# A change to a kernel

A Trainium2 kernel in raw Bass. Each change is traced through the code before it is run; then its result is given, and at the end why.

## The inputs

From the reference program:

~~~python
kernel_name = 'mk_sandwich_d1_jaxref_r8_2a0493'
~~~

The reference program's inputs, by name, type and shape:

~~~text
L0_attn_x: float32 [4, 512, 256]
L0_attn_Wq: float32 [2048, 256]
L0_attn_Wkv: float32 [256, 256]
L0_attn_Wkvh: float32 [32, 256]
L0_attn_Wg: float32 [32, 256]
L0_attn_Wout: float32 [256, 2048]
L0_ffn_router: float32 [256, 8]
L0_ffn_w_up_gate: float32 [8, 256, 352]
L0_ffn_w_down: float32 [8, 176, 256]
L0_ffn_shared_w_up_gate: float32 [256, 1408]
L0_ffn_shared_w_down: float32 [704, 256]
~~~

## The kernel

This version passes the check below. Parts that the changes do not touch are left out, as marked.

~~~python
from contextlib import ExitStack
import numpy as np
import concourse.bass as bass
from concourse import mybir
F32 = mybir.dt.float32
F32R = mybir.dt.float32r
BF16 = mybir.dt.bfloat16
U32 = mybir.dt.uint32
ALU = mybir.AluOpType
ACT = mybir.ActivationFunctionType
AX = mybir.AxisListType
P = 128
EPS = 1e-5
NT = 4
ROW_AT = [0, 128, 384, 768]
COL_AT = [0, 512, 896, 1152]
PACKED = 1280
S_BANKS = [[3], [2, 0], [1]]
PT_BANKS = [[0], [1, 3], [2]]
def s_slot(nt):
    return {3: (0, 0), 2: (1, 0), 0: (1, 384), 1: (2, 0)}[nt]
def pt_slot(mt):
    return {0: (0, 0), 1: (1, 0), 3: (1, 384), 2: (0, 0)}[mt]
def decoder_layer(nc, x, wq, w0, wout, cos_t, sin_t, ident, causal, before, iota8,
                  router, w_up, w_dn, sw_up, sw_dn, out, dims):
    B, SEQ, H, D, E, NE, NS, CAP, HID, SHID = dims
# ... lines 27 to 30 left out
    UNITS = H * B
    H2 = HID - P
    UPW = 3 * P - (P - 64 - H2)
    SCALE = float(1.0 / np.sqrt(D))
# ... lines 35 to 57 left out
    inv_dram = nc.dram_tensor("inverse_sums", [UNITS, SEQ], F32).ap()
# ... lines 59 to 62 left out
    with ExitStack() as ctx:
        def sem(name):
            return ctx.enter_context(nc.semaphore(name))
        ps = [ctx.enter_context(nc.psum_tensor(f"ps{i}", [P, 512], F32)) for i in range(8)]
        ps_qo = ps[0]
        ps_s = [ps[1], ps[2], ps[3]]
        ps_pt = [ps[4], ps[5]]
        ps_acc = [ps[6], ps[7]]
        slab0 = -(-nc.sbuf_base // 32) * 32
        KB = 1024
        SLAB = 207 * KB
        ctx.enter_context(nc.sbuf_tensor("slab", [P, SLAB // 4], F32))
        def place(name, at, shape, dt=F32):
            return nc.alloc_sbuf_tensor_at(name, [P] + list(shape), dt, offset=slab0 + at)
        X_AT, XT_HI, XT_LO, Y_AT = 0, 16 * KB, 32 * KB, 48 * KB
        R1 = 64 * KB
        R2 = R1 + 40 * KB
        PT_AT = R2 + 72 * KB
# ... lines 81 to 94 left out
        q_sw = place("q_sw", Y_AT, [SEQ])
        q_cos = place("q_cos", Y_AT + 2 * KB, [SEQ])
        kh_row = place("kh_row", Y_AT + 4 * KB, [2, SEQ])
        q_hi = place("q_hi", Y_AT + 8 * KB, [2, SEQ], F32R)
        k_hi = place("k_hi", Y_AT + 12 * KB, [2, SEQ], F32R)
        PLAIN = 2
        q_rot = place("q_rot", Y_AT + 8 * KB, [PLAIN, SEQ])
        kh = place("kh", Y_AT + 12 * KB, [PLAIN, SEQ])
# ... lines 103 to 111 left out
        k_lo = place("k_lo", R2 + 44 * KB, [2, SEQ], F32R)
# ... lines 113 to 117 left out
        pt = place("pt", PT_AT, [2, PACKED])
        rope_sb = place("rope_sb", ROPE, [2 * SEQ])
        cos_sb, sin_sb = rope_sb[:, 0:SEQ], rope_sb[:, SEQ:2 * SEQ]
# ... lines 121 to 126 left out
        k_sw = place("k_sw", R2 + 42 * KB, [SEQ])
# ... lines 128 to 153 left out
        def split_view(n, at=0):
# ... lines 155 to 158 left out
        at = R2
# ... lines 160 to 169 left out
        at = R2 + 32 * KB
# ... lines 171 to 189 left out
        vcol = small("vcol", [TPB, B * H])
# ... lines 191 to 207 left out
        id_in, rope_in, consts_in, w0_in = sem("id_in"), sem("rope_in"), sem("consts_in"), sem("w0_in")
# ... lines 209 to 213 left out
        dve_c = sem("dve_c")
        w0_hi_ready, w0_split, rt_hi_ready, consts_made = (
            sem("w0_hi_ready"), sem("w0_split"), sem("rt_hi_ready"), sem("consts_made"))
# ... lines 217 to 236 stand in the diff
        var2_ready, rstd2_ready, std2_ready, shift_ready = (
            sem("var2_ready"), sem("rstd2_ready"), sem("std2_ready"), sem("shift_ready"))
        xn2_ready, out_normed = sem("xn2_ready"), sem("out_normed")
# ... lines 240 to 264 left out
        def head(i):
            return i % H
        def batch(i):
            return i // H
# ... lines 269 to 283 left out
        def xg_src(bank):
            return ps[2][:, 0:EO * P].rearrange("p (o n) -> p o n", o=EO) if bank == 2 else ps[bank][:]
# ... lines 286 to 289 left out
        GATE_BANK, KEY_BANK, VALUE_BANK = [2, 4, 5, 6], [1, 5, 6, 7], [7, 6, 7, 6]
# ... lines 291 to 308 left out
        def scatters_of(b, i):
            at = [route_step(b) + n for n in SCATTER_AT]
            return [m for m in range(2 * TPB) if at[m] == i or (i == UNITS and at[m] >= UNITS)]
        LOGIT_BANK = [None, None, 4, 6]
        TOKEN_AT = [(3, SPARE_AT), (3, SPARE_AT), (6, 0), (7, 0)]
# ... lines 314 to 335 left out
        def _(sp):
# ... lines 337 to 351 left out
                                     wout[d * WCH:(d + 1) * WCH].rearrange("h d e -> d h e")).then_inc(wo_in[d], 16)
            sp.wait_ge(hc_ready, 1)
# ... lines 354 to 361 stand in the diff
            def spread_inverse(i):
                sp.wait_ge(inv_ready, i + 1)
# ... lines 364 to 372 left out
            def load_shared(part):
                for n, a, at, p_, a2, at2, w in RUNS:
                    if p_ == part:
                        wide, wide2 = min(P, SHID - a * P), SHW[part][a2]
                        src = sw_up[n][:, :, 2 * P * a:2 * P * a + 2 * wide].rearrange("p o (k w) -> p o k w", k=2)
                        dst = sw_raw[part][:, :, 2 * P * a2:2 * P * a2 + 2 * wide2].rearrange("p o (k w) -> p o k w", k=2)
                        for o in range(EO):
                            sp.dma_start(dst[:, o, :, at2:at2 + w], src[:, o, :, at:at + w]).then_inc(sw_in, 16)
# ... lines 381 to 385 left out
            for i in range(UNITS):
# ... lines 387 to 392 left out
                if i + 5 < UNITS:
# ... lines 394 to 400 left out
                if i + 2 < UNITS:
                    spread_inverse(i + 2)
            sp.wait_ge(proj_psum, UNITS)
# ... lines 404 to 449 left out
        def _(act):
            act.dma_start(x_sb[:, 2:TPB, :], x_v[0, :, 2:TPB, :]).then_inc(x_in_rest, 16)
# ... lines 452 to 458 stand in the diff
            def normalize_x(b):
                act.wait_ge(xshift_ready, b)
                if b >= 2:
                    act.wait_ge(xt_psum, (b - 1) * EO)
                for t in range(TPB):
                    g = b * TPB + t
                    act.activation(xn[:, b % 2, t, :], x_sb[:, g, :], ACT.Identity, scale=rstd[:, g:g + 1],
                                   bias=shift[:, g:g + 1]).then_inc(xn_ready, 1)
            def head_of(b):
                for o in range(EO):
                    act.wait_ge(xt_psum, b * EO + o + 1)
                    act.copy(xt_hi[:, o, tok(b)], ps[TURN_BANKS[b][o]][:]).then_inc(xt_hi_ready, 1)
            def gates_of(b):
                act.wait_ge(gate_psum, b + 1)
                rows, src = slice(2 * H * b, 2 * H * (b + 1)), ps[GATE_BANK[b]]
                if b:
                    act.copy(kvh_t[rows, :], src[0:2 * H, :])
                    act.copy(f_t[rows, :], src[2 * H:4 * H, :]).then_inc(gate_copied, 1)
                else:
                    act.activation(f_t[rows, :], src[2 * H:4 * H, :], ACT.Sigmoid).then_inc(gate_copied, 1)
            def sigmoids():
# ... lines 480 to 491 stand in the diff
            def head_of_wq(h0, h1):
                act.wait_ge(wq_in[h0 // WCH], 16)
                act.copy(wq_hi[:, h0:h1, :, :].rearrange("p h o d -> p (h o d)"),
                         wq_raw[:, h0:h1, :].rearrange("p h n -> p (h n)")).then_inc(wq_hi_ready, 1)
# ... lines 496 to 507 stand in the diff
                    act.wait_ge(max_ready, 3 * i + (k + 1))
                    if i >= 2:
                        act.wait_ge(pt_psum, 3 * (i - 1))
                    for nt in tiles:
                        bank, at = s_slot(nt)
                        w = P * (nt + 1)
                        ins = act.activation(prob[:, i % 2, ROW_AT[nt]:ROW_AT[nt] + w], ps_s[bank][:, at:at + w], ACT.Exp,
                                             scale=-1.0, bias=neg_max[:, i % 2, nt:nt + 1], accum_out=row_sum[:, i % 2, nt:nt + 1])
                    ins.then_inc(exp_ready, 1)
            def first_turned(i):
                act.wait_ge(pt_psum, 3 * i + 1)
                if i >= 2:
                    act.wait_ge(o_psum, i - 1)
# ... lines 521 to 526 stand in the diff
                    act.wait_ge(s_psum, 3 * (i - 1))
                act.copy(k_hi[:, i % 2, :], kh_row[:, i % 2, :]).then_inc(kh_hi_ready, 1)
            def head_of_queries(i):
                act.wait_ge(q_sum_ready, i + 1 - PLAIN)
                if i >= 2:
                    act.wait_ge(s_psum, 3 * (i - 1))
                act.copy(q_hi[:, i % 2, :], q_sw[:]).then_inc(q_hi_ready, 1)
            def head_of_output(i):
# ... lines 535 to 537 left out
                act.copy(o_hi[:, i % 2, :], o_t[:]).then_inc(o_hi_ready, 1)
            def x_normed(b, tiles=range(TPB)):
                act.wait_ge(shift_ready, b + 1)
                if b == 0:
                    act.wait_ge(kh_scaled, 2 * H - PLAIN)
                elif b == 1:
                    act.wait_ge(rows_known, 1)
                    act.wait_ge(o_psum, 2 * H)
                else:
                    act.wait_ge(q_psum, UNITS)
                for t in tiles:
                    g = b * TPB + t
                    act.activation(xn2_tile(g), x_sb[:, g, :], ACT.Identity, scale=rstd[:, g:g + 1],
                                   bias=shift[:, g:g + 1]).then_inc(xn2_ready, 1)
            def head_of_quarter(b, n):
# ... lines 553 to 555 left out
                act.copy(xt_hi[:, o, at:at + 2 * P], ps_s[SPARE][:, SPARE_AT:SPARE_AT + 2 * P]).then_inc(xt_hi_ready, 1)
            def half_of_logits(b, half):
                act.wait_ge(logit_psum, 2 * b + half + 1)
                act.wait_ge(o_psum, H * (b + 2))
                act.copy(logit_rows[b][0:32, half * 2 * P:(half + 1) * 2 * P], ps_s[SPARE][0:32, SPARE_AT:SPARE_AT + 2 * P]) \
                    .then_inc(logit_copied, 1)
            def turned_head(b):
                for o in range(EO):
                    act.wait_ge(xt_psum, halves(b, o + 1))
                    act.copy(xt_hi[:, o, tok(b)], ps[turn_bank(b, o)][:]).then_inc(xt_hi_ready, 1)
# ... lines 566 to 570 left out
            def logits_copied(g):
                act.wait_ge(logit_psum, logit_parts(g))
                act.copy(logit_rows[g][0:32, :], ps[LOGIT_BANK[g]][0:32, :]).then_inc(logit_copied, 1)
            def factors_as_columns(k):
                act.wait_ge(vcol_psum, k + 1)
                if k:
                    src = ps[5][:].rearrange("p (m b c) -> p m b c", m=TPB, b=B)[:, :, 1:, H:]
                    act.copy(vcol[:, :, H:].rearrange("p m (b h) -> p m b h", b=B - 1), src).then_inc(vcol_ready, 1)
                else:
                    src = ps[6][:, 0:TPB * 2 * H].rearrange("p (m c) -> p m c", m=TPB)[:, :, H:]
                    act.copy(vcol[:, :, 0:H], src).then_inc(vcol_ready, 1)
# ... lines 582 to 584 left out
            act.copy(w0_hi[:], w0_raw[:]).then_inc(w0_hi_ready, 1)
            head_of_wq(0, WCH)
            head_of(0)
# ... lines 588 to 610 stand in the diff
            head_of(3)
            for h in range(WO_FIRST):
# ... lines 613 to 626 stand in the diff
                if i + 3 < UNITS:
                    head_of_keys(i + 3)
                if wq_head(i) is not None:
                    head_of_wq(wq_head(i), wq_head(i) + 1)
                if i == UNITS - 1:
# ... lines 632 to 635 left out
                if i + 2 < UNITS:
                    exps(i + 2, [0])
                if i + 3 < UNITS:
# ... lines 639 to 641 left out
                if i + 2 < UNITS:
                    exps(i + 2, [1, 2])
                if i == UNITS - 2:
                    x_normed(ROUTED)
                head_of_output(i)
                for b, n in routes(i):
                    if 0 <= n < 4:
                        head_of_quarter(b, n)
                    elif 4 <= n < 6:
                        half_of_logits(b, n - 4)
            def first_sum(j):
                for half in range(2):
                    act.wait_ge(sy_psum, 2 * j + half + 1)
                    t = j * TPB + 2 * half
                    act.copy(y_sb[:, t:t + 2, :].rearrange("p t e -> p (t e)"), ps[6 + half][:]).then_inc(sy_taken, 1)
# ... lines 657 to 670 left out
            def expert_head(e):
                for k, (bank, dst) in enumerate(XG_BANKS):
                    act.wait_ge(xg_psum, 3 * e + (k + 1))
                    act.copy(xg_dst(xg_hi, dst), xg_src(bank)).then_inc(xg_hi_ready, 1)
            def expert_steps(e0, last):
                for r in range(2):
# ... lines 677 to 687 left out
                    for k, (t0, n) in enumerate(YO_BANKS):
                        act.wait_ge(yo_psum, 3 * e + (k + 1))
                        act.copy(yo[:, t0:t0 + n, :], ps[6 + k % 2][:, 0:n * E]).then_inc(yo_ready, 1)
            def down_head(e, r):
                act.wait_ge(dn_in[r], 8 * (e - r) + 16)
                act.copy(dn_hi, dn_sb[:, r, 0, :])
                act.copy(dn2_both[0:LO, :], dn_sb[0:LO, r, 1, :])
                act.copy(dn2_both[LO:LO + H2, :], dn_sb[0:H2, r, 1, :]).then_inc(dn_hi_ready, 1)
# ... lines 696 to 701 left out
            for n, (t0, t1) in enumerate(LAST_LN):
# ... lines 703 to 707 left out
                for t in range(t0, t1):
                    act.activation(y_sb[:, t, :], y_sb[:, t, :], ACT.Identity, scale=rstd[:, t:t + 1],
                                   bias=out_shift[:, t:t + 1]).then_inc(out_normed, 1)
        @block.tensor
        def _(pe):
            pe.wait_ge(id_in, 16)
            def turn_x(b):
# ... lines 715 to 718 left out
                if b == 3:
                    pe.wait_ge(k_cos_ready, 3)
# ... lines 721 to 729 left out
            def gates(b):
                pe.wait_ge(w0_split, 1)
                pe.wait_ge(xt_lo_ready, (b + 1) * EO)
                if b == 2:
                    pe.wait_ge(k_cos_ready, 2)
                project_rows(ps[GATE_BANK[b]][:], slice(2 * P, 3 * P), b).then_inc(gate_psum, 1)
            def keys(b):
# ... lines 737 to 739 left out
                project_rows(ps[KEY_BANK[b]][:], slice(0, P), b).then_inc(k_psum, 1)
# ... lines 741 to 748 left out
            def turn_factors(k):
                pe.wait_ge(hc_ready, k + 1)
                bank, n = (5, 2 * H * B) if k else (6, 2 * H)
                if not k:
                    pe.wait_ge(v_ready, 2)
                for mt in range(TPB):
                    ins = pe.transpose(ps[bank][:, mt * n:(mt + 1) * n], hc_t[0:n, mt * P:(mt + 1) * P], id_f[0:n, 0:n])
# ... lines 756 to 762 stand in the diff
                if i < H:
                    pe.wait_ge(wq_ready, wq_part(i) + 1)
                h, b = head(i), batch(i)
                three_pass(pe, ps_qo[:], lambda o: wq_hi[:, h, o, :], lambda o: wq_lo[:, h, o, :],
# ... lines 767 to 773 stand in the diff
                    if i:
                        pe.wait_ge(exp_ready, 3 * (i - 1) + (k + 1))
                    for nt in tiles:
                        bank, at = s_slot(nt)
                        w = P * (nt + 1)
                        qs = slice(nt * P, (nt + 1) * P)
                        passes = ((q_rot, kh),) if i < PLAIN else ((q_hi, k_hi), (q_hi, k_lo), (q_lo, k_hi))
                        for j, (q_, k_) in enumerate(passes):
                            ins = pe.matmul(ps_s[bank][:, at:at + w], q_[:, r, qs], k_[:, r, 0:w],
                                            start=(nt == tiles[0] and j == 0),
                                            stop=(nt == tiles[-1] and j == len(passes) - 1))
                    ins.then_inc(s_psum, 1)
            def turn_probs(i, groups):
# ... lines 787 to 795 stand in the diff
                        pe.wait_ge(pt_first_ready, i + 1)
                    for mt in PT_BANKS[k]:
                        bank, at = pt_slot(mt)
                        for nt in range(mt, NT):
                            src = ROW_AT[nt] + mt * P
                            dst = at + (nt - mt) * P
                            ins = pe.transpose(ps_pt[bank][:, dst:dst + P], prob[:, i % 2, src:src + P], id_f[:])
# ... lines 803 to 815 stand in the diff
                                        start=(mt == 0), stop=(mt == PT_BANKS[-1][-1]))
                ins.then_inc(o_psum, 1)
            def gather_output(i):
                h, b, r = head(i), batch(i), i % 2
# ... lines 820 to 832 left out
            def turn(b):
                pe.wait_ge(xn2_ready, (b + 1) * TPB)
                if b == ROUTED:
                    pe.wait_ge(exp_ready, 3 * UNITS)
# ... lines 837 to 853 left out
            def spare_free(i):
                for b, n in routes(i):
                    if 0 < n <= 4:
                        pe.wait_ge(xt_lo_ready, quarters(b, n))
                    elif 4 < n <= 6:
                        pe.wait_ge(logit_copied, 2 * b + n - 4)
                    elif n == TURN_LOGITS + 1:
                        pe.wait_ge(token_taken, b + 1)
                    elif n == POSITIONS + 1:
                        pe.wait_ge(pos_taken, b + 1)
            def route_piece(i):
                spare_free(i)
                for b, n in routes(i):
                    if 0 <= n < 10 and i + 2 < UNITS:
# ... lines 868 to 870 left out
                    elif 4 <= n < 6:
                        half_of_logits(b, n - 4)
                    elif n == TURN_LOGITS:
                        turn_logits(b)
                    elif n == POSITIONS:
# ... lines 876 to 880 left out
            def turn_logits(g):
                pe.wait_ge(logit_copied, logit_parts(g))
                bank, at = TOKEN_AT[g]
                for t in range(TPB):
                    ins = pe.transpose(ps[bank][:, at + t * 32:at + (t + 1) * 32], logit_rows[g][0:32, t * P:(t + 1) * P],
# ... lines 886 to 902 left out
            pe.wait_ge(k_cos_ready, 1)
# ... lines 904 to 920 left out
            for i in range(UNITS):
                if i:
                    turn_probs(i, [0, 1])
                if i + 2 < UNITS:
# ... lines 925 to 927 left out
                if i + 2 < UNITS:
                    scores(i + 2, [2])
                if i == UNITS - 1:
# ... lines 931 to 934 left out
                if i == 1:
                    pe.wait_ge(v_ready, B)
                    pe.wait_ge(k_cos_ready, B)
                if i:
                    gather_output(i - 1)
                if i + 4 < UNITS:
                    queries(i + 4)
            gather_output(UNITS - 1)
# ... lines 943 to 1050 left out
        def _(dve):
# ... lines 1052 to 1063 left out
            def stats_of_x(b):
# ... lines 1065 to 1073 left out
                if b:
                    done(ins)
                    dve.tensor_scalar(neg_mean[:, ts], mv[:, ts, 0], -1.0, None, ALU.mult)
# ... lines 1077 to 1079 left out
            def normalize_first():
                dve.wait_ge(std_ready, 1)
                done(dve.reciprocal(rstd[:, 0:TPB], std[:, 0:TPB]))
                for t in range(TPB):
                    dve.tensor_scalar(xn[:, 0, t, :], x_sb[:, t, :], mv[:, t, 0:1], rstd[:, t:t + 1],
                                      ALU.subtract, ALU.mult).then_inc(xn_ready, 1)
            def rest_of(b):
                for o in range(EO):
# ... lines 1088 to 1097 stand in the diff
                n = 2 * H * B if k else 2 * H
                dve.wait_ge(f_ready, 1) if k else dve.wait_ge(gate_copied, 1)
                dve.memset(fcum_t[0:n, 0:1], 1.0)
                done(dve.tensor_tensor_scan(fcum_t[0:n, 1:SEQ], f_t[0:n, 0:SEQ - 1], ones_t[0:n, 0:SEQ - 1], 1.0,
                                            ALU.mult, ALU.mult))
            def scaled_gates(k):
                n = 2 * H * B if k else 2 * H
                done(dve.tensor_tensor(kvh_t[0:n, :], kvh_t[0:n, :] if k else ps[GATE_BANK[0]][0:n, :], fcum_t[0:n, :], ALU.mult))
            def sums_of_gates(k):
                n = 2 * H * B if k else 2 * H
                if k:
# ... lines 1109 to 1116 stand in the diff
                    dve.wait_ge(s_psum, 3 * i + (k + 1))
                    for nt in S_BANKS[k]:
                        bank, at = s_slot(nt)
                        s_ = ps_s[bank][:, at:at + P * (nt + 1)]
                        ins = dve.tensor_tensor_reduce(s_, s_, causal_row[:, (NT - 1 - nt) * P:], 1.0, BIG, ALU.add, ALU.min,
# ... lines 1122 to 1142 stand in the diff
                if i:
                    dve.wait_ge(o_lo_ready, i)
                dve.tensor_tensor(o_t[:], ps_qo[:], inv_row[:, i % 2, :], ALU.mult).then_inc(o_ready, 1)
# ... lines 1146 to 1152 left out
            def rest_of_wo(h):
                dve.wait_ge(wo_hi_ready, h + 1)
                dve.tensor_tensor(wo_lo[:, h, :], wo_raw[:, h, :], wo_hi[:, h, :].bitcast(F32), ALU.subtract) \
# ... lines 1156 to 1160 left out
            def tile_stats(t0, t1, src):
                for t in range(t0, t1):
                    ins = dve.bn_stats(stats[:, t, :], src(t))
# ... lines 1164 to 1175 left out
            def normalize_y(b, t):
                dve.wait_ge(rstd2_ready, 2 * b + 1)
                g = b * TPB + t
                dve.tensor_scalar(y_tile(b, t), y_tile(b, t), mv[:, g, 0:1], rstd[:, g:g + 1],
                                  ALU.subtract, ALU.mult).then_inc(y_n_ready, 1)
# ... lines 1181 to 1183 left out
            def shift_of(ts, shift):
                dve.scalar_tensor_tensor(shift[:, ts], mv[:, ts, 0], -1.0, rstd[:, ts], ALU.mult, ALU.mult) \
# ... lines 1186 to 1189 left out
            def rest_of_turned(b):
                for o in range(EO):
                    dve.wait_ge(xt_hi_ready, halves(b, o + 1))
                    dve.tensor_tensor(xt_lo[:, o, tok(b)], ps[turn_bank(b, o)][:], xt_hi[:, o, tok(b)].bitcast(F32),
                                      ALU.subtract).then_inc(xt_lo_ready, 1)
            def split_shared(n):
# ... lines 1196 to 1199 left out
                dve.tensor_tensor(sw_lo, sw_raw[n], sw_hi.bitcast(F32), ALU.subtract).then_inc(sw_split, 1)
            def first_scaled_keys(i):
                dve.wait_ge(kh_row_in[i], 16)
                dve.wait_ge(kt_ready, 1)
                dve.tensor_tensor(kh[:, i, :], kt[:, tok(0)], kh_row[:, i, :], ALU.mult).then_inc(kh_ready, 1)
            def rest_of_quarter(b, n):
# ... lines 1206 to 1208 left out
                dve.tensor_tensor(xt_lo[:, o, at:at + 2 * P], ps_s[SPARE][:, SPARE_AT:SPARE_AT + 2 * P],
                                  xt_hi[:, o, at:at + 2 * P].bitcast(F32), ALU.subtract).then_inc(xt_lo_ready, 1)
            def best_experts(g):
                logit, top, top_at = tables[g][0:3]
                dve.wait_ge(token_psum, g + 1)
                bank, at = TOKEN_AT[g]
                turned = ps[bank][:, at:at + TPB * 32].rearrange("p (t c) -> p t c", t=TPB)
# ... lines 1216 to 1223 left out
            def choose(g):
                logit, top, top_at, top_f, oh = tables[g][0:5]
                ins = dve.tensor_tensor(gap[:, group_tiles(g)], top[:, :, 1], top[:, :, 0], ALU.subtract)
# ... lines 1227 to 1234 left out
                ins = dve.tensor_tensor_scan(counts[g][:].rearrange("p e t -> p (e t)"),
                                             same_expert[:].rearrange("p e t -> p (e t)"),
                                             chosen[g][:].rearrange("p e t -> p (e t)"), 0.0, ALU.mult, ALU.add)
# ... lines 1238 to 1242 left out
            def find_slots(g):
# ... lines 1244 to 1249 left out
                for k in range(2):
                    ins = dve.tensor_tensor(pos_oh[:, k, :, :], oh[:, k, :, :], pos_sb[:], ALU.mult)
# ... lines 1252 to 1254 left out
                dve.scalar_tensor_tensor(slot[:], expert_of, float(CAP), pos[:, :, ts], ALU.mult, ALU.add)
                done(dve.tensor_scalar(keep[:, :, ts], pos[:, :, ts], float(CAP), None, ALU.is_lt))
                done(dve.scalar_tensor_tensor(slot_in[:], keep[:, :, ts], -SKIP, slot[:], ALU.mult, ALU.add))
                dve.tensor_scalar(at_in[:, :, ts], slot_in[:], SKIP, None, ALU.add).then_inc(slots_ready, 1)
                done(dve.tensor_scalar(pos[:, :, ts], pos[:, :, ts], float(CAP - 1), None, ALU.min))
                dve.scalar_tensor_tensor(at_out[:, :, ts], expert_of, float(CAP), pos[:, :, ts], ALU.mult, ALU.add) \
                    .then_inc(rows_known, 1)
            stats_of_x(0)
            normalize_first()
# ... lines 1264 to 1288 stand in the diff
            for h in range(WO_FIRST):
                rest_of_wo(h)
            for i in range(UNITS):
# ... lines 1292 to 1297 left out
                if i + 1 < UNITS:
# ... lines 1299 to 1313 left out
                for b, n in routes(i):
                    if 1 <= n < 5:
                        rest_of_quarter(b, n - 1)
                    elif n == TURN_LOGITS + 1:
                        if b:
                            dve.wait_ge(kh_scaled, 3 * H - PLAIN)
                        best_experts(b)
                    elif n == TURN_LOGITS + 2:
                        choose(b)
                    elif n == POSITIONS + 1:
                        find_slots(b)
# ... lines 1325 to 1346 stand in the diff
                for i in tiles:
                    w, n = SHW[j // B][i], SHG[j // B][i]
# ... lines 1349 to 1351 left out
                    dve.tensor_tensor(s_hid[0:w, j % 2, i, :], s_sg[0:w, i, :], ups, ALU.mult).then_inc(s_hid_ready, 1)
# ... lines 1353 to 1389 left out
            done(dve.tensor_tensor(cw[:, 1, :], cw[:, 0, :], egap[:], ALU.mult))
            done(dve.tensor_tensor(cw[:], cw[:], keep[:], ALU.mult))
            def expert_rest(e):
                for k, (bank, o) in enumerate(XG_BANKS):
                    dve.wait_ge(xg_hi_ready, 3 * e + (k + 1))
                    dve.tensor_tensor(xg_dst(xg_lo, o), xg_src(bank), xg_dst(xg_hi, o).bitcast(F32),
                                      ALU.subtract).then_inc(xg_ready, 1)
            def expert_steps(e0, last):
                for r in range(2):
                    e = e0 + r
                    for c in range(2):
# ... lines 1401 to 1404 left out
                        dve.tensor_tensor(hid[:, c, :], sg[:, c, :], ps[4][:, 0:HC], ALU.mult).then_inc(gu_free, 1)
# ... lines 1406 to 1408 left out
                        dve.tensor_tensor(hid_lo[:, cs], hid[:, c, :], hid_hi[:, cs].bitcast(F32),
                                          ALU.subtract).then_inc(hid_ready, 1)
                        dve.wait_ge(silu_ready, 2 * m + 2)
                        dve.tensor_tensor(hid2[0:H2, c, :], sg2[0:H2, c, :], ps[5][64:64 + H2, 0:HC],
                                          ALU.mult).then_inc(gu_free, 1)
# ... lines 1414 to 1416 left out
                        dve.tensor_tensor(hid2_both[LO:LO + H2, cs], hid2[0:H2, c, :],
                                          hid2_both[0:H2, cs].bitcast(F32), ALU.subtract).then_inc(hid_ready, 1)
# ... lines 1419 to 1429 left out
            def routed_sum(pair):
                for k in range(2):
                    for t in range(2 * pair, 2 * pair + 2):
# ... lines 1433 to 1436 left out
                        dve.scalar_tensor_tensor(y_sb[:, t, :], got[:, g % GR, :], cw[:, k, t:t + 1], y_sb[:, t, :],
                                                 ALU.mult, ALU.add).then_inc(got_used, 1)
# ... lines 1439 to 1472 left out
        def _(pool):
# ... lines 1474 to 1476 left out
            pool.tensor_tensor(w0_lo[:], w0_raw[:], w0_hi[:].bitcast(F32), ALU.subtract).then_inc(w0_split, 1)
            def rest_of_wq(h0, h1):
                pool.wait_ge(wq_hi_ready, wq_part(h0) + 1)
                hs = slice(h0, h1)
                pool.tensor_tensor(wq_lo[:, hs, :, :].rearrange("p h o d -> p (h o d)"),
                                   wq_raw[:, hs, :].rearrange("p h n -> p (h n)"),
                                   wq_hi[:, hs, :, :].bitcast(F32).rearrange("p h o d -> p (h o d)"),
                                   ALU.subtract).then_inc(wq_ready, 1)
            def inverse_std(b):
# ... lines 1486 to 1489 left out
                pool.tensor_tensor(shift[:, ts], neg_mean[:, ts], rstd[:, ts], ALU.mult).then_inc(xshift_ready, 1)
            def constants():
# ... lines 1492 to 1494 left out
                pool.wait_ge(rt_hi_ready, 1)
                pool.tensor_tensor(rt_lo[:], rt_raw[:], rt_hi[:].bitcast(F32), ALU.subtract)
# ... lines 1497 to 1510 stand in the diff
                if i < PLAIN:
                    pool.tensor_tensor(q_rot[:, i, :], q_cos[:], q_sw[:], ALU.add).then_inc(q_ready, 1)
                else:
                    pool.tensor_tensor(q_sw[:], q_cos[:], q_sw[:], ALU.add).then_inc(q_sum_ready, 1)
            def rest_of_queries(i):
# ... lines 1516 to 1521 stand in the diff
                    .then_inc(kh_scaled, 1)
            def rest_of_output(i):
                pool.wait_ge(o_hi_ready, i + 1)
                pool.tensor_tensor(o_lo[:, i % 2, :], o_t[:], o_hi[:, i % 2, :].bitcast(F32), ALU.subtract) \
# ... lines 1526 to 1544 left out
                    if m == 0 and b == 0:
                        pool.wait_ge(slots_cleared, 8 * 16)
                    scatter(b, m)
# ... lines 1548 to 1565 stand in the diff
            for i in range(UNITS):
                if i:
# ... lines 1568 to 1578 stand in the diff
                        inverse_std2(b, n // 9)
                    if n == 5 or n == 7:
                        add_y(b, n // 7)
                for b in range(ROUTED):
                    scatters(b, i)
                if i + 3 < UNITS:
# ... lines 1585 to 1587 left out
            rest_of_output(UNITS - 1)
            for b in range(ROUTED):
                scatters(b, UNITS)
# ... lines 1591 to 1597 left out
            def split_up(e, r, first):
# ... lines 1599 to 1604 left out
                pool.tensor_tensor(lo, up_raw[:, r, :, :], hi.bitcast(F32), ALU.subtract).then_inc(up_ready, 1)
            def rest_of_down(e, r):
                pool.wait_ge(dn_hi_ready, e + 1)
                pool.tensor_tensor(dn_lo, dn_sb[:, r, 0, :], dn_hi.bitcast(F32), ALU.subtract)
                pool.tensor_tensor(dn2_lo[0:H2, :], dn_sb[0:H2, r, 1, :], dn2_both[0:H2, :].bitcast(F32),
                                   ALU.subtract).then_inc(dn_ready, 1)
# ... lines 1611 to 1631 left out
def kernel(**inputs):
# ... lines 1633 to 1639 left out
    B, SEQ, E = x.shape
    D = wkv.shape[0] // 2
    H = wq.shape[0] // D
# ... lines 1643 to 1670 left out
    arrays = {
# ... lines 1672 to 1676 left out
        "sin_t": _np.concatenate([-sin, sin]).astype(f32),
# ... lines 1678 to 1694 left out
~~~

## The check

Each version is built for the chip and then run in the instruction-level simulator with its race detector on. The run must end, and the outputs must be finite and agree with the reference within bounds. A version can fail by a data race, a semaphore race, a deadlock, NaN or inf, wrong values, a read of memory that it has not written, or a refusal by the build. The simulator fills memory that was never written with NaN and refuses most reads of bytes that still belong to an earlier tile. The race detector takes semaphore waits and drains, with what follows from them, as order. Queue order serves between TensorE's matmuls and transposes, except in the row-tile case below; on another engine it does not order a compute instruction's write after an earlier compute instruction's read, whatever the distance. It also counts as data races, when nothing orders them, two engines on one PSUM bank and 32-partition quadrant, reads included; two matmuls from different row tiles of one tiling mode into one bank and quadrant; and two Pool instructions in which different Q7 cores both read or both write the same 16 partitions, the cores being counted from each operand's start partition. A wait on an engine's compute instruction covers its earlier compute instructions. Most reads of SBUF or PSUM bytes last written under another tensor's name are refused, padding included.

## Change 1, to the kernel above

~~~diff
--- before.py
+++ after.py
@@ -217,20 +217,22 @@
         var_ready, std_ready, xn_ready = sem("var_ready"), sem("std_ready"), sem("xn_ready")
         rstd_ready, xshift_ready = sem("rstd_ready"), sem("xshift_ready")
         xt_psum, xt_hi_ready, xt_lo_ready = sem("xt_psum"), sem("xt_hi_ready"), sem("xt_lo_ready")
-        k_psum, k_swapped, k_cos_ready, k_sin_ready, kt_ready = (
-            sem("k_psum"), sem("k_swapped"), sem("k_cos_ready"), sem("k_sin_ready"), sem("kt_ready"))
+        k_psum, k_cos_ready, k_sin_ready, kt_ready = (
+            sem("k_psum"), sem("k_cos_ready"), sem("k_sin_ready"), sem("kt_ready"))
         gate_psum, gate_copied, v_psum = sem("gate_psum"), sem("gate_copied"), sem("v_psum")
         v_ready = sem("v_ready")
         f_ready, hc_ready, vcol_psum, vcol_ready = sem("f_ready"), sem("hc_ready"), sem("vcol_psum"), sem("vcol_ready")
         wq_hi_ready, wq_ready, wo_hi_ready, wo_ready = (
             sem("wq_hi_ready"), sem("wq_ready"), sem("wo_hi_ready"), sem("wo_ready"))
-        q_psum, q_swapped, q_cos_ready, q_sin_ready, q_sum_ready, q_hi_ready, q_ready = (
-            sem("q_psum"), sem("q_swapped"), sem("q_cos_ready"), sem("q_sin_ready"), sem("q_sum_ready"),
+        q_psum, q_cos_ready, q_sin_ready, q_sum_ready, q_hi_ready, q_ready = (
+            sem("q_psum"), sem("q_cos_ready"), sem("q_sin_ready"), sem("q_sum_ready"),
             sem("q_hi_ready"), sem("q_ready"))
-        kh_scaled, kh_hi_ready, kh_ready = sem("kh_scaled"), sem("kh_hi_ready"), sem("kh_ready")
+        kh_scaled, kh_hi_ready, kh_ready, k_lo_ready = (
+            sem("kh_scaled"), sem("kh_hi_ready"), sem("kh_ready"), sem("k_lo_ready"))
         s_psum, max_ready, exp_ready, inv_ready = sem("s_psum"), sem("max_ready"), sem("exp_ready"), sem("inv_ready")
         inv_stored, inv_row_in = ([sem(f"{n}{r}") for r in range(2)] for n in ("inv_stored", "inv_row_in"))
-        pt_psum, pt_first_ready, pt_rest_ready = sem("pt_psum"), sem("pt_first_ready"), sem("pt_rest_ready")
+        pt_psum, pt_first_ready, pt_second_ready, pt_rest_ready = (
+            sem("pt_psum"), sem("pt_first_ready"), sem("pt_second_ready"), sem("pt_rest_ready"))
         o_psum, o_ready, o_hi_ready, o_lo_ready = sem("o_psum"), sem("o_ready"), sem("o_hi_ready"), sem("o_lo_ready")
         proj_psum, y_taken = sem("proj_psum"), sem("y_taken")
         y_n_ready, x2_ready = sem("y_n_ready"), sem("x2_ready")
@@ -354,8 +356,10 @@
             sp.dma_start(kvh_dram[0:2 * H, :], hc_t[0:2 * H, :]).then_inc(kvh_stored, 16)
             sp.wait_ge(kvh_stored, 16)
             def load_kh_row(i):
-                if i >= 2:
+                if 2 <= i < 2 + PLAIN:
                     sp.wait_ge(kh_ready, i - 1)
+                elif i >= 2 + PLAIN:
+                    sp.wait_ge(k_lo_ready, i - 1 - PLAIN)
                 row = batch(i) * 2 * H + head(i)
                 sp.dma_start(kh_row[:, i % 2, :], kvh_dram[row:row + 1, :].to_broadcast([P, SEQ])) \
                     .then_inc(kh_row_in[i % 2], 16)
@@ -452,7 +456,8 @@
             act.dma_start(wq_raw[:, 0:WCH, :].rearrange("p h (o d) -> p h o d", o=EO),
                           wq[0:WCH].rearrange("h p o d -> p h o d")).then_inc(wq_in[0], 16)
             act.dma_start(cos_sb, cos_t).then_inc(rope_in, 16)
-            act.dma_start(sin_sb, sin_t).then_inc(rope_in, 16)
+            act.dma_start(sin_sb[0:64, :], sin_t[64:P, :]).then_inc(rope_in, 16)
+            act.dma_start(sin_sb[64:P, :], sin_t[0:64, :]).then_inc(rope_in, 16)
             def std_of_first():
                 act.wait_ge(var_ready, 1)
                 act.activation(std[:, 0:TPB], mv[:, 0:TPB, 1], ACT.Sqrt, bias=eps_sb[:, 0:1]).then_inc(std_ready, 1)
@@ -480,12 +485,6 @@
                 act.wait_ge(gate_copied, B)
                 act.wait_ge(hc_ready, 1)
                 act.activation(f_t, f_t, ACT.Sigmoid).then_inc(f_ready, 1)
-            def swapped_keys(b):
-                act.wait_ge(k_psum, b + 1)
-                if b:
-                    act.wait_ge(kt_ready, b)
-                act.mul(k_sw[0:64, :], ps[KEY_BANK[b]][64:128, :], -SCALE)
-                act.mul(k_sw[64:128, :], ps[KEY_BANK[b]][0:64, :], -SCALE).then_inc(k_swapped, 1)
             def values_of(b):
                 act.wait_ge(v_psum, b + 1)
                 act.copy(vp[:, b * TPB:(b + 1) * TPB, :], ps[VALUE_BANK[b]][:]).then_inc(v_ready, 1)
@@ -496,12 +495,6 @@
             def head_of_wo(h):
                 act.wait_ge(wo_in[h // WCH], 16)
                 act.copy(wo_hi[:, h, :], wo_raw[:, h, :]).then_inc(wo_hi_ready, 1)
-            def swap_q(i):
-                act.wait_ge(q_psum, i + 1)
-                if i:
-                    act.wait_ge(q_ready, i)
-                act.copy(q_sw[0:64, :], ps_qo[64:128, :])
-                act.copy(q_sw[64:128, :], ps_qo[0:64, :]).then_inc(q_swapped, 1)
             def exps(i, groups=range(3)):
                 for k in groups:
                     tiles = S_BANKS[k]
@@ -521,6 +514,15 @@
                 col = batch(i) * H + head(i)
                 act.activation(pt[:, i % 2, COL_AT[0]:COL_AT[0] + SEQ], ps_pt[0][:], ACT.Copy,
                                scale=vcol[:, 0, col:col + 1]).then_inc(pt_first_ready, 1)
+            def second_turned(i):
+                col = batch(i) * H + head(i)
+                act.wait_ge(pt_psum, 3 * i + 2)
+                for mt in PT_BANKS[1]:
+                    bank, at = pt_slot(mt)
+                    w = SEQ - mt * P
+                    ins = act.activation(pt[:, i % 2, COL_AT[mt]:COL_AT[mt] + w], ps_pt[bank][:, at:at + w], ACT.Copy,
+                                         scale=vcol[:, mt, col:col + 1])
+                ins.then_inc(pt_second_ready, 1)
             def head_of_keys(i):
                 act.wait_ge(kh_scaled, i + 1 - PLAIN)
                 if i >= 2:
@@ -588,23 +590,17 @@
             gates_of(0)
             act.activation(neg_max[:, 0, 1:2], eps_sb[:, 0:1], ACT.Exp)
             normalize_x(1)
-            swapped_keys(0)
             head_of(1)
             values_of(0)
-            swap_q(0)
             gates_of(1)
             normalize_x(2)
-            swapped_keys(1)
             values_of(1)
-            swap_q(1)
             factors_as_columns(0)
             head_of(2)
             head_of_wq(WCH, 2 * WCH)
             exps(0)
-            swap_q(2)
             normalize_x(3)
             gates_of(2)
-            swapped_keys(2)
             head_of_keys(2)
             head_of_queries(2)
             values_of(2)
@@ -613,14 +609,12 @@
                 head_of_wo(h)
             exps(1)
             for i in range(UNITS):
-                if i + 3 < UNITS:
-                    swap_q(i + 3)
                 first_turned(i)
+                second_turned(i)
                 if i and wo_head(i - 1) is not None:
                     head_of_wo(wo_head(i - 1))
                 if i == 0:
                     gates_of(B - 1)
-                    swapped_keys(B - 1)
                     values_of(B - 1)
                 if i == 2:
                     sigmoids()
@@ -756,7 +750,7 @@
                 ins.then_inc(vcol_psum, 1)
             def queries(i):
                 if i:
-                    pe.wait_ge(q_swapped, i)
+                    pe.wait_ge(q_sin_ready, i)
                     pe.wait_ge(q_cos_ready, i)
                 if i >= 4:
                     pe.wait_ge(o_ready, i - 3)
@@ -767,7 +761,7 @@
                            lambda o: xt_hi[:, o, tok(b)], lambda o: xt_lo[:, o, tok(b)]).then_inc(q_psum, 1)
             def scores(i, groups=range(3)):
                 pe.wait_ge(q_ready, i + 1)
-                pe.wait_ge(kh_ready, i + 1)
+                pe.wait_ge(kh_ready, i + 1) if i < PLAIN else pe.wait_ge(k_lo_ready, i + 1 - PLAIN)
                 r = i % 2
                 for k in groups:
                     tiles = S_BANKS[k]
@@ -787,9 +781,9 @@
                 pe.wait_ge(exp_ready, 3 * i + 3)
                 for k in groups:
                     if k == 0 and i:
-                        pe.wait_ge(pt_rest_ready, 2 * i)
+                        pe.wait_ge(pt_rest_ready, i)
                     if k == 1 and i:
-                        pe.wait_ge(pt_rest_ready, 2 * i - 1)
+                        pe.wait_ge(pt_second_ready, i)
                     if k == 1 and i == FACTOR_STEP + 1:
                         pe.wait_ge(vcol_ready, 2)
                     if k == 2:
@@ -803,13 +797,13 @@
                     ins.then_inc(pt_psum, 1)
             def weigh_values(i):
                 n = min(i + 4, UNITS)
-                pe.wait_ge(q_swapped, n)
+                pe.wait_ge(q_sin_ready, n)
                 pe.wait_ge(q_cos_ready, n)
                 if i:
                     pe.wait_ge(o_ready, i)
                 b = batch(i)
                 for k, tiles in enumerate(PT_BANKS):
-                    pe.wait_ge(pt_rest_ready, 2 * i + k) if k else pe.wait_ge(pt_first_ready, i + 1)
+                    pe.wait_ge((pt_first_ready, pt_second_ready, pt_rest_ready)[k], i + 1)
                     for mt in tiles:
                         cols = slice(COL_AT[mt], COL_AT[mt] + SEQ - mt * P)
                         ins = pe.matmul(ps_qo[:, mt * P:SEQ], vp[:, b * TPB + mt, :], pt[:, i % 2, cols],
@@ -1088,10 +1082,14 @@
                     dve.wait_ge(xt_hi_ready, b * EO + o + 1)
                     dve.tensor_tensor(xt_lo[:, o, tok(b)], ps[TURN_BANKS[b][o]][:],
                                       xt_hi[:, o, tok(b)].bitcast(F32), ALU.subtract).then_inc(xt_lo_ready, 1)
-            def cos_of_keys(b):
+            def rope_products_of_keys(b):
                 if b:
                     dve.wait_ge(kt_ready, b)
-                dve.wait_ge(k_swapped, b + 1)
+                dve.wait_ge(k_psum, b + 1)
+                src = ps[KEY_BANK[b]]
+                dve.scalar_tensor_tensor(k_sw[0:64, :], src[64:P, :], -SCALE, sin_sb[64:P, :], ALU.mult, ALU.mult)
+                dve.scalar_tensor_tensor(k_sw[64:P, :], src[0:64, :], -SCALE, sin_sb[0:64, :], ALU.mult, ALU.mult) \
+                    .then_inc(k_sin_ready, 1)
                 dve.scalar_tensor_tensor(k_cos[:], ps[KEY_BANK[b]][:], -SCALE, cos_sb, ALU.mult, ALU.mult) \
                     .then_inc(k_cos_ready, 1)
             def products_of_gates(k):
@@ -1109,8 +1107,12 @@
                     dve.wait_ge(vcol_ready, 1)
                     dve.wait_ge(kvh_stored, 16)
                 dve.tensor_tensor_scan(hc_t[0:n, :], ones_t[0:n, :], kvh_t[0:n, :], 0.0, ALU.mult, ALU.add).then_inc(hc_ready, 1)
-            def cos_q(i):
-                dve.wait_ge(q_swapped, i + 1)
+            def rope_products(i):
+                dve.wait_ge(q_psum, i + 1)
+                if i:
+                    dve.wait_ge(q_ready, i)
+                dve.tensor_tensor(q_sw[0:64, :], ps_qo[64:P, :], sin_sb[64:P, :], ALU.mult)
+                dve.tensor_tensor(q_sw[64:P, :], ps_qo[0:64, :], sin_sb[0:64, :], ALU.mult).then_inc(q_sin_ready, 1)
                 dve.tensor_tensor(q_cos[:], ps_qo[:], cos_sb, ALU.mult).then_inc(q_cos_ready, 1)
             def maxima(i, groups=range(3)):
                 for k in groups:
@@ -1122,21 +1124,14 @@
                                                        neg_max[:, i % 2, nt:nt + 1])
                     ins.then_inc(max_ready, 1)
             def rest_turned(i):
-                col = batch(i) * H + head(i)
+                mt, col = PT_BANKS[2][0], batch(i) * H + head(i)
                 if i >= 2:
                     dve.wait_ge(o_psum, i - 1)
-                for k in (1, 2):
-                    dve.wait_ge(pt_psum, 3 * i + (k + 1))
-                    for mt in PT_BANKS[k]:
-                        bank, at = pt_slot(mt)
-                        w = SEQ - mt * P
-                        ins = dve.tensor_scalar(pt[:, i % 2, COL_AT[mt]:COL_AT[mt] + w], ps_pt[bank][:, at:at + w],
-                                                vcol[:, mt, col:col + 1], None, ALU.mult)
-                    ins.then_inc(pt_rest_ready, 1)
-            def rest_of_keys(i):
-                dve.wait_ge(kh_hi_ready, i + 1 - PLAIN)
-                dve.tensor_tensor(k_lo[:, i % 2, :], kh_row[:, i % 2, :], k_hi[:, i % 2, :].bitcast(F32), ALU.subtract) \
-                    .then_inc(kh_ready, 1)
+                dve.wait_ge(pt_psum, 3 * i + 3)
+                bank, at = pt_slot(mt)
+                w = SEQ - mt * P
+                dve.tensor_scalar(pt[:, i % 2, COL_AT[mt]:COL_AT[mt] + w], ps_pt[bank][:, at:at + w],
+                                  vcol[:, mt, col:col + 1], None, ALU.mult).then_inc(pt_rest_ready, 1)
             def divide_output(i):
                 dve.wait_ge(o_psum, i + 1)
                 dve.wait_ge(inv_row_in[i % 2], 16 * (i // 2 + 1))
@@ -1264,25 +1259,24 @@
             rest_of(0)
             stats_of_x(1)
             products_of_gates(0)
-            dve.wait_ge(rope_in, 32)
+            dve.wait_ge(rope_in, 48)
             scaled_gates(0)
             sums_of_gates(0)
-            cos_of_keys(0)
+            rope_products_of_keys(0)
             rest_of(1)
-            cos_q(0)
+            rope_products(0)
             stats_of_x(2)
             first_scaled_keys(0)
-            cos_of_keys(1)
+            rope_products_of_keys(1)
             stats_of_x(3)
             dve.wait_ge(consts_made, 1)
             maxima(0)
-            cos_q(1)
+            rope_products(1)
             first_scaled_keys(1)
             rest_of(2)
-            cos_q(2)
-            cos_of_keys(2)
+            rope_products(2)
+            rope_products_of_keys(2)
             inverses(0)
-            rest_of_keys(2)
             maxima(1)
             rest_of(3)
             dve.wait_ge(vcol_ready, 1)
@@ -1325,22 +1319,22 @@
                 if i > 1 and wo_head(i - 2) is not None:
                     rest_of_wo(wo_head(i - 2))
                 if i + 3 < UNITS:
-                    cos_q(i + 3)
+                    rope_products(i + 3)
+                if i == 0:
+                    rope_products_of_keys(B - 1)
+                if i + 2 < UNITS:
+                    maxima(i + 2, [0])
                 rest_turned(i)
-                if i == 0:
-                    cos_of_keys(B - 1)
                 if i + 2 < UNITS:
-                    maxima(i + 2)
+                    maxima(i + 2, [1, 2])
                 if i == UNITS - 1:
                     rest_of_turned(ROUTED)
                 divide_output(i)
                 if i == 0:
                     dve.wait_ge(kt_ready, B)
-                if i + 3 < UNITS:
-                    rest_of_keys(i + 3)
                 if i == UNITS - 3:
                     dve.wait_ge(q_psum, UNITS)
-                    dve.wait_ge(kh_ready, UNITS)
+                    dve.wait_ge(k_lo_ready, UNITS - PLAIN)
                     dve.wait_ge(scattered[0], 2 * TPB * 16)
                     split_shared(0)
             def shared_hidden(j, tiles=range(SH)):
@@ -1497,14 +1491,9 @@
                 pool.memset(causal_row[:, 0:SEQ - P], 0.0)
                 pool.tensor_scalar(causal_row[:, SEQ - P:], causal_f[:], -1.0, None, ALU.mult).then_inc(consts_made, 1)
             def roped_keys(b):
-                pool.wait_ge(k_swapped, b + 1)
-                pool.tensor_tensor(k_sw[:], k_sw[:], sin_sb, ALU.mult).then_inc(k_sin_ready, 1)
                 pool.wait_ge(k_sin_ready, b + 1)
                 pool.wait_ge(k_cos_ready, b + 1)
                 pool.tensor_tensor(kt[:, tok(b)], k_cos[:], k_sw[:], ALU.add).then_inc(kt_ready, 1)
-            def sin_q(i):
-                pool.wait_ge(q_swapped, i + 1)
-                pool.tensor_tensor(q_sw[:], q_sw[:], sin_sb, ALU.mult).then_inc(q_sin_ready, 1)
             def rotate(i):
                 pool.wait_ge(q_cos_ready, i + 1)
                 pool.wait_ge(q_sin_ready, i + 1)
@@ -1516,6 +1505,10 @@
                 pool.wait_ge(q_hi_ready, i + 1 - PLAIN)
                 pool.tensor_tensor(q_lo[:, i % 2, :], q_sw[:], q_hi[:, i % 2, :].bitcast(F32), ALU.subtract) \
                     .then_inc(q_ready, 1)
+            def rest_of_keys(i):
+                pool.wait_ge(kh_hi_ready, i + 1 - PLAIN)
+                pool.tensor_tensor(k_lo[:, i % 2, :], kh_row[:, i % 2, :], k_hi[:, i % 2, :].bitcast(F32), ALU.subtract) \
+                    .then_inc(k_lo_ready, 1)
             def scale_keys(i):
                 pool.wait_ge(kh_row_in[i % 2], 16 * (i // 2 + 1))
                 pool.tensor_tensor(kh_row[:, i % 2, :], kt[:, tok(batch(i))], kh_row[:, i % 2, :], ALU.mult) \
@@ -1548,18 +1541,15 @@
             inverse_std(1)
             rest_of_wq(0, WCH)
             constants()
-            pool.wait_ge(rope_in, 32)
             roped_keys(0)
-            sin_q(0)
             rotate(0)
             inverse_std(2)
             roped_keys(1)
             inverse_std(3)
-            sin_q(1)
             rotate(1)
             scale_keys(2)
-            sin_q(2)
             rotate(2)
+            rest_of_keys(2)
             rest_of_wq(WCH, 2 * WCH)
             roped_keys(2)
             rest_of_queries(2)
@@ -1568,11 +1558,12 @@
                     rest_of_output(i - 1)
                 if i + 3 < UNITS:
                     scale_keys(i + 3)
-                    sin_q(i + 3)
                     rotate(i + 3)
                 if i == 0:
                     roped_keys(B - 1)
                     pool.wait_ge(kt_ready, B)
+                if i + 3 < UNITS:
+                    rest_of_keys(i + 3)
                 for b in range(B - 1):
                     n = i - back_step(b)
                     if n == 2 or n == 9:
~~~

### Trace

1. Hunks in order.
 - Semaphores: `k_swapped` and `q_swapped` go; `k_lo_ready` and `pt_second_ready` come.
 - `load_kh_row`: the wait for a free kh_row slot splits at i = 4.
 - `sin_sb` is loaded by two half DMAs with the halves exchanged; rope_in total becomes 48.
 - ACT loses `swapped_keys` and `swap_q`, and gains `second_turned` (ps_pt[1], bank 5, into pt).
 - PE: `queries` and `weigh_values` wait on q_sin_ready; `scores` on k_lo_ready; `turn_probs` and `weigh_values` use the new pt counts.
 - DVE: `rope_products_of_keys` and `rope_products` write k_sw and q_sw; `rest_turned` handles group 2 only; `rest_of_keys` leaves; `maxima(i + 2, [0])` moves ahead of `rest_turned(i)`.
 - Pool: loses the sin products and gains `rest_of_keys`.

2. Is the exchanged table right? sin_sb[64:128] holds sin_t[0:64]. `q_sw[0:64, :]` = ps_qo[64:128] * sin_sb[64:128] = ps_qo[64:128] * sin_t[0:64], the old swap followed by the sin product. The other half mirrors it, and keys carry -SCALE once in both products. The three rope DMAs give 48, and DVE waits for 48 before any read. The printed Pool code no longer reads the table.

3. Are the operands legal? Each half product has one PSUM and one SBUF input, both starting at partition 64 or both at 0, with a 4-byte output at the other half. The Trainium skill's "VectorE: DVE Perf Modes" page makes its hang out of two SBUF inputs in different quadrants, and there is only one here. `k_lo` on Pool has SBUF operands only.

4. Reuse of q_sw and q_cos: `rope_products(i)` waits q_ready >= i. For i = 1 that is rotate(0), the reader. For i = 3 it is rest_of_queries(2), which waited q_hi_ready 1, so the ACT read is behind it too. k_sw and k_cos are guarded by kt_ready >= b. PE writes ps_qo only after both q_sin_ready and q_cos_ready, and each counts one per unit up to UNITS.

5. Key counts. kh_ready now ends at 2. `load_kh_row(2)` waits 1 and `load_kh_row(3)` waits 2. `load_kh_row(4)` waits k_lo_ready 1, which is unit 2, the previous owner of slot 0. For i = UNITS-1 it waits UNITS-4, unit UNITS-3. `scores(2)` waits k_lo_ready 1. `split_shared(0)` waits UNITS-2, reached by rest_of_keys(UNITS-1) in Pool trip UNITS-4. No printed wait still asks kh_ready for more than 2.
 Overwriting k_lo: Pool waits kh_hi_ready, and ACT before that waited `s_psum, 3 * (i - 1)`, thus scores(i-2) is complete. kh_row, scaled by Pool, is ordered through kh_scaled, ACT and kh_hi_ready.

6. pt groups. Group 1 writes columns 512..895 and 1152..1279, group 0 writes 0..511, group 2 writes 896..1151: disjoint. Slot reuse on ACT is covered by `first_turned`, which already waited o_psum i-1; DVE keeps its own wait. PE trip 1: group 0 waits pt_rest_ready 1 (bank 4's last reader), group 1 waits pt_second_ready 1 (bank 5's reader). Group 2 waits pt_first_ready. `weigh_values(i)` waits i+1 on all three. ACT reads bank 5 while DVE reads bank 4, so they do not collide.

7. Does ACT read vcol safely as its own earlier output? `factors_as_columns(0)` precedes `exps(0)`; PE waits exp_ready 3 and then raises pt_psum, on which ACT waits. The later columns pass through PE's `vcol_ready, 2` wait at FACTOR_STEP+1, whose value is not printed.

8. `maxima(i + 2, [0])` before `rest_turned(i)`: can it overwrite neg_max that exps(i) still reads? It waits s_psum 3(i+2)+1. PE issued that after exp_ready 3(i+1)+1, and ACT's exps(i) is older. The s_psum wait carries that order. It does not need rest_turned(i) either, unless left-out lines 925 to 927 make it so.

9. Deadlock in the prologue. Pool now stops in rest_of_keys(2) until ACT's head_of_keys(2), which follows exps(0), normalize_x(3) and gates_of(2). exps(0) needs maxima(0), with Pool's constants already made; normalize_x(3) needs inverse_std(3), earlier on Pool. gates(2) needs xt_lo_ready 3*EO and k_cos_ready 2, both from DVE lines that precede any need of Pool work after this stop. The one thing delayed is rest_of_wq(WCH, 2*WCH); rotate(2) already came before it, so queries(2) cannot need it. Whether queries(3) comes before gates(2) and needs it is in left-out lines.

10. Deadlock in the loop. Trip 0: ACT runs first_turned(0), second_turned(0), gates_of(3), values_of(3), head_of_keys(3); Pool runs scale_keys(3), rotate(3), roped_keys(3), rest_of_keys(3). DVE supplies rope_products(3) and the keys product first, waiting q_ready 3 from the Pool prologue. A middle trip i: rest_of_keys(i+3) waits for ACT's head_of_keys(i+3), which waits scores(i+1) from the previous PE trip. scores(i+2) needs only k_lo of trip i-1. At the last trips the guards drop i+3 and i+2 together on all engines. No cycle appears.

11. Which orders travelled through the removed ACT steps? Formerly k_cos_ready b+1 implied k_swapped b+1, hence all of ACT before it. Scores(0) writes bank 2, where gates(0) lay. After `pe.wait_ge(k_cos_ready, 1)`, DVE has gone through products_of_gates(0), which waits gate_copied 1, so ACT's read is covered.
 Bank 5 is less comfortable. `gates_of(2)` reads it on ACT after exps(0), and `turn_probs(0, [1])` writes it with only exp_ready 3 printed. The old k_cos_ready 3 wait in turn_x(3) covered it; the new count does not involve gates_of(2). If gates(3) is issued before that transpose, xt_lo_ready 4*EO brings in head_of(3), later on ACT than gates_of(2), and closes it. That PE order is in lines 904 to 920, and TURN_BANKS[3] is unprinted, so no fault is established.

12. The same question for turn_factors(1), which writes bank 5 after waiting hc_ready 2. hc_ready gives no order against second_turned(FACTOR_STEP). Placed after weigh_values(FACTOR_STEP), its pt_second_ready wait orders it. The call site is not printed.

13. Weighing: arithmetic, counts, slots and progress all close on printed lines. The remaining danger is a bank 5 PSUM race, possible only under an unseen PE order. The riskiest new access is second_turned's ACT read of bank 5; in the steady loop it is closed by `pe.wait_ge(pt_second_ready, i)`. The forecast is a pass, with a data race as the runner-up.

Verdict before the run: it passes the check (chance of passing: 66 in 100).

### Result

The version passed the check. It also gave the right result on a Trainium2 chip.

## Why change 1 passed

A near version failed with a data race:

~~~text
PsumBankConflict: PSUM bank conflict (core 0): DVE READ(ps5) and the earlier Activation READ(ps5) both use PSUM bank 5, partitions 0-31, and nothing orders them: the earlier instruction is Activation instruction #54 and engine DVE is only synchronized with Activation instructions through #52.
Prior Instruction I-906 : ACT Activation wait:S[pt_psum]>=2 out=[dt.float32@pt_76_set+512:[[2560, 128], [1, 384]]] in=[dt.float32@ps5_set:[[512, 128], [1, 384]], 0, dt.float32@vcol_163_set+64:[[256, 128], [1, 1]], 0] func=ActivationFunctionType.Copy  update:S[pt_second_ready]++1
[cut]
~~~

From that version to this one (the hunks that bear on the fault; 3 others are left out):

~~~diff
--- before.py
+++ after.py
@@ -516,10 +516,12 @@
                                scale=vcol[:, 0, col:col + 1]).then_inc(pt_first_ready, 1)
             def second_turned(i):
-                mt = PT_BANKS[1][0]
-                bank, at = pt_slot(mt)
-                w, col = SEQ - mt * P, batch(i) * H + head(i)
+                col = batch(i) * H + head(i)
                 act.wait_ge(pt_psum, 3 * i + 2)
-                act.activation(pt[:, i % 2, COL_AT[mt]:COL_AT[mt] + w], ps_pt[bank][:, at:at + w], ACT.Copy,
-                               scale=vcol[:, mt, col:col + 1]).then_inc(pt_second_ready, 1)
+                for mt in PT_BANKS[1]:
+                    bank, at = pt_slot(mt)
+                    w = SEQ - mt * P
+                    ins = act.activation(pt[:, i % 2, COL_AT[mt]:COL_AT[mt] + w], ps_pt[bank][:, at:at + w], ACT.Copy,
+                                         scale=vcol[:, mt, col:col + 1])
+                ins.then_inc(pt_second_ready, 1)
             def head_of_keys(i):
                 act.wait_ge(kh_scaled, i + 1 - PLAIN)
@@ -1125,9 +1124,9 @@
                                                        neg_max[:, i % 2, nt:nt + 1])
                     ins.then_inc(max_ready, 1)
-            def rest_turned(i, k):
-                mt, col = PT_BANKS[k][-1], batch(i) * H + head(i)
+            def rest_turned(i):
+                mt, col = PT_BANKS[2][0], batch(i) * H + head(i)
                 if i >= 2:
                     dve.wait_ge(o_psum, i - 1)
-                dve.wait_ge(pt_psum, 3 * i + (k + 1))
+                dve.wait_ge(pt_psum, 3 * i + 3)
                 bank, at = pt_slot(mt)
                 w = SEQ - mt * P
@@ -1322,10 +1321,9 @@
                 if i + 3 < UNITS:
                     rope_products(i + 3)
-                rest_turned(i, 1)
                 if i == 0:
                     rope_products_of_keys(B - 1)
                 if i + 2 < UNITS:
                     maxima(i + 2, [0])
-                rest_turned(i, 2)
+                rest_turned(i)
                 if i + 2 < UNITS:
                     maxima(i + 2, [1, 2])
~~~

The easiest place to break is bank 5. `PT_BANKS[1]` is `[1, 3]`, and `pt_slot` puts both tiles in `ps_pt[1]`, which is `ps[5]`, at columns 0 and 384. The near version shared them out: `second_turned` copied `PT_BANKS[1][0]` on ACT, and `rest_turned(i, 1)` copied `PT_BANKS[1][-1]` on DVE. Both waited for `pt_psum` 3i+2 (DVE also for `o_psum` i-1 from unit 2 on), and nothing ordered one read against the other.

The message shows ACT reading `ps5` with 384 columns into pt+512 on `wait:S[pt_psum]>=2`, which is tile 1 of unit 0. The DVE read is not printed in full; likely it is `rest_turned(0, 1)`.

The rule stands in the message and on the Trainium skill's PSUM page: two engines on one bank and quadrant collide, reads against reads included, at disjoint columns too.

Here `for mt in PT_BANKS[1]:` keeps both reads on ACT, and DVE reads only tile 2 in bank 4. Bank 4 also serves ACT's `first_turned`, but PE waits `pt_first_ready` i+1 before writing group 2, and DVE waits `pt_psum` 3i+3, so those two reads are ordered. In `turn_probs`, PE rewrites bank 5 only after `pe.wait_ge(pt_second_ready, i)`.

The trace in hindsight. The forecast was right. Step 6 decided it: group 1 is wholly ACT's, and "ACT reads bank 5 while DVE reads bank 4".

Step 9 is false in "The one thing delayed is rest_of_wq(WCH, 2*WCH)": `roped_keys(2)` and `rest_of_queries(2)` also stand behind the added `rest_of_keys(2)`. This does no harm: of Pool's keys, `rope_products_of_keys(2)` needs only `kt_ready` 2, which `roped_keys(1)` gives, and the run ended without a deadlock.

Steps 7, 8, 9, 11 and 12 rested partly on left-out lines. The pass settles for the simulator that the PE order leaves no bank 5 race with `gates_of(2)` or `turn_factors(1)`, and that no cycle forms. The passing version has no second fault.

To carry over. When PSUM evacuation is redistributed between ScalarE and VectorE, check that tiles packed into one bank and sharing a 32-partition quadrant are read by a single engine or that the two reads are ordered, as by a semaphore wait; disjoint columns do not help.
